# A change to a kernel

A Trainium2 kernel in raw Bass. Each change is traced through the code before it is run; then its result is given, and at the end why.

## The inputs

From the reference program:

~~~python
kernel_name = 'mk_macaron_d1_jaxref_r8_c8e553'
~~~

The reference program's inputs, by name, type and shape:

~~~text
L0_attn_x: float32 [4, 1024, 128]
L0_attn_W_disp: float32 [128, 256]
L0_attn_W_val: float32 [128, 128]
L0_attn_rel_pos_emb: float32 [64, 16]
L0_attn_W_strain: float32 [16, 16]
L0_attn_W_pos: float32 [16, 16]
L0_attn_W_bond: float32 [16, 1]
L0_attn_W_dmg: float32 [16, 16]
L0_attn_b_dmg: float32 [16]
L0_attn_W_dmg_out: float32 [16, 1]
L0_attn_b_dmg_out: float32 [1]
L0_attn_W_cproj: float32 [128, 128]
L0_ffn_rms_w: float32 [128]
L0_ffn_gate_w: float32 [8, 128]
L0_ffn_W1: float32 [8, 128, 512]
L0_ffn_b1: float32 [8, 512]
L0_ffn_W2: float32 [8, 512, 128]
L0_ffn_b2: float32 [8, 128]
~~~

## The kernel

This version passes the check below. Parts that the changes do not touch are left out, as marked.

~~~python
import concourse.bass as bass
from concourse import mybir
from contextlib import ExitStack
def prog(nc, x, W_disp, W_val, rel_pos_emb, W_strain, W_pos, W_bond, W_dmg, b_dmg, W_dmg_out,
         b_dmg_out, W_cproj, rms_w, gate_w, W1, b1, W2, b2, out):
    fp32 = mybir.dt.float32
    i32 = mybir.dt.int32
    u32 = mybir.dt.uint32
    ALU = mybir.AluOpType
    ACT = mybir.ActivationFunctionType
    AX = mybir.AxisListType
    B, T, D = x.shape
    HORIZON, BD = rel_pos_emb.shape
    H = W_disp.shape[1] // BD
    HS = D // H
    P = 128
    TILES = B * T // P
    TB = T // P
    HH = P // BD
    HALVES = H // HH
    BANK = 512
    NB = T // BANK
    OFFS = 16
    GROUPS = HORIZON // OFFS
    PAD = 16
    LTW = GROUPS * T + HORIZON
    KEYS = 64
    BANDW = KEYS + HORIZON
    LN_EPS = 1e-5
    RMS_EPS = 1e-6
    E, _, FF = W1.shape
    FC = FF // P
    UNROLL = 8
    EARLY = TILES - TB
    HALF = TILES // 2
    FIRST = (0, HALF, 0, EARLY)
    COUNT = (HALF, HALF, EARLY, TB)
    SORTED = (TILES + 2 * (E - 1), TILES + 2 * (E - 1))
    ROWS0 = (0, HALF + E - 1, 0, EARLY + E - 1)
    SORTED_ROWS = (TILES + 2 * E) * P
    KNOWN = HALF + E
    LEAD = 4
    MADE, MOMENTS_AT, ROOTS_AT, APPLY_AT = 31, (37, 39), 41, 43
    NUMERATORS, CPROJ = (8, 10), (10, 12)
    ADD_X, TURN, GATE, SHIFT, RANK, ROUTE = (11, 13), 14, 15, 16, 17, 18
    SCATTER_LATE = 22
    ADD_EARLY = 37
    NORMS = (((0, 1, 2, 3),), ((0, 1), (2, 3)), ((0, 1, 2), (3,)))
    UNITS = 2 * B
    QUADS = 16
    SKEWS = 16
    ctx = ExitStack()
    with ctx:
        def sb(name, shape, dt=fp32):
            return ctx.enter_context(nc.sbuf_tensor(name, shape, dt))
        def pb(name, cols):
            return ctx.enter_context(nc.psum_tensor(name, [P, cols], fp32))
        def sem(name):
            return ctx.enter_context(nc.semaphore(name))
        def window(first, dims):
            return bass.AP(tensor=first.tensor, offset=first.offset, ap=[first.ap[0]] + dims)
        X = sb("X", [P, TILES, D])
        YT = sb("YT", [P, B * T])
        A = [sb(f"A{i}", [P, 4, T]) for i in range(4)]
        DQ, BQ = A[0:2], A[2:4]
        DPAD = [sb(f"DPAD{i}", [P, PAD + T]) for i in range(2)]
        DNOW = [sb(f"DNOW{i}", [P, 4 + T]) for i in range(2)]
        SPAD = sb("SPAD", [P, PAD + T])
        LTF = [sb("LT0", [P, LTW]), sb("LT1", [P, LTW])]
        LT = [lt[:, 0:GROUPS * T].rearrange("p (g t) -> p g t", g=GROUPS) for lt in LTF]
        R = sb("R", [P, 4 * T + 4 * HH * HORIZON + 2 * 2 * HH * BANDW])
        assert R.shape[1] >= 2 * E * FF + UNROLL * (D + 1)
        SPAREAT = 2 * E * FF
        SPARE = R[:, SPAREAT:SPAREAT + UNROLL * (D + 1)]
        SPAREN = SPARE.rearrange("p (n d) -> p n d", d=D + 1)
        LTSF = R[:, 0:GROUPS * T]
        LTS = LTSF.rearrange("p (g s) -> p g s", g=GROUPS)
        WT = [R[:, GROUPS * T + i * HH * HORIZON:GROUPS * T + (i + 1) * HH * HORIZON].rearrange(
            "p (g j k) -> p g j k", g=HH // 2, k=2) for i in range(4)]
        BWAT = GROUPS * T + 4 * HH * HORIZON
        BWF = [R[:, BWAT + i * 2 * HH * BANDW:BWAT + (i + 1) * 2 * HH * BANDW].rearrange(
            "p (i c) -> p i c", i=2) for i in range(2)]
        BW = [bw.rearrange("p i (g c k) -> p i g c k", g=HH // 2, k=2) for bw in BWF]
        LTS_BW = [R[:, i * 2 * HH * BANDW:(i + 1) * 2 * HH * BANDW].rearrange("p (i c) -> p i c", i=2)
                  for i in range(2)]
        VGAP = 48
        VF = sb("V", [P, TB * 4 * VGAP])
        assert VF.shape[1] >= HH * BANDW
        V = VF[:, :].rearrange("p (n q c) -> p n q c", n=TB, q=4)
        RD = sb("RD", [P, T])
        SPREAD = RD[:, :].rearrange("p (n j h) -> p n j h", j=OFFS, h=HH)
        M4 = sb("M4", [P, GROUPS, TB, HH])
        M8 = sb("M8", [P, TB, HH])
        UID = LTF[0][:, 0:TILES * (D + 1)].rearrange("p (n d) -> p n d", d=D + 1)
        U = UID[:, :, 0:D]
        YG = LTF[1][:, 0:TILES * D].rearrange("p (n d) -> p n d", d=D)
        AF = [A[i // 2][:, 2 * (i % 2):2 * (i % 2) + 2, :].rearrange("p i t -> p (i t)") for i in range(8)]
# ... lines 98 to 100 left out
        UT = [[AF[2][:, 0:T], AF[3][:, 0:T]], [DNOW[1][:, 0:T], AF[6][:, T:2 * T]]]
        GTAT = (0, 8 * HALF * E, 0, 8 * EARLY * E)
        GT = [[AF[5][:, GTAT[g] + i * COUNT[g] * E:GTAT[g] + (i + 1) * COUNT[g] * E].rearrange(
            "p (n e) -> p n e", e=E) for i in range(8)] for g in range(4)]
        XS = [AF[4][:, i * (D + 1):(i + 1) * (D + 1)] for i in range(UNROLL)]
        XST = [AF[6][:, i * P:(i + 1) * P] for i in range(2)]
        HB = [AF[7][:, i * FF:(i + 1) * FF] for i in range(2)]
        HS_ = [[AF[0][:, i * FF:(i + 1) * FF] for i in range(2)],
# ... lines 109 to 111 left out
        YB = [AF[6][:, (2 + i) * D:(3 + i) * D] for i in range(4)]
        STAT = AF[4][:, 1040:1040 + 6 * TILES].rearrange("p (k n) -> p k n", k=6)
        POS = AF[4][:, 1232:1264].bitcast(u32)
        SCORE = AF[4][:, 1264:1296]
        SMALL = AF[4][:, 1296:1344].rearrange("p (k e) -> p k e", k=6)
        CNTI = AF[4][:, 1344:1352].bitcast(i32)
        EIDF = AF[4][:, 1352:1400]
        EID = AF[4][:, 1400:1448].bitcast(i32)
        PARTS = AF[4][:, 1448:1496].rearrange("p (n k) -> p n k", k=6)
        STEP = AF[4][:, 1448:1496]
        ARG = AF[4][:, 1496:1528]
        MOMENTS = AF[4][:, 1920:1984].rearrange("p (n k) -> p n k", k=2)
        ROOT, BIAS = AF[4][:, 1984:2016], AF[4][:, 2016:2048]
        MARKS = [AF[7][:, 0:KNOWN * E], AF[7][:, KNOWN * E:2 * KNOWN * E], AF[5][:, GTAT[3]:GTAT[3] + (EARLY + E) * E],
                 AF[4][:, 1792:1792 + (TB + E) * E]]
        ONES = AF[4][:, 1536:1536 + P]
        TRI = AF[4][:, 1664:1664 + P]
        COLS = sb("COLS", [P, E + 1 + E * FC])
        B1C = COLS[:, E + 1:E + 1 + E * FC]
        GATEW = sb("GATEW", [P, E])
        GATEC = sb("GATEC", [P, E])
        IT = sb("IT", [P, 4], i32)
        ITF = sb("ITF", [P, 4])
        COL = sb("COL", [P, 128])
        CMASK = sb("CMASK", [P, HORIZON + 48])
        IDENT = sb("IDENT", [P, P])
        SELROW = sb("SELROW", [P, P])
        WSEL = sb("WSEL", [P, 2, 4, 32])
        BDMG = sb("BDMG", [P, 1])
        BOUTH = sb("BOUTH", [P, 1])
        PCOL = sb("PCOL", [P, HORIZON])
        G0 = sb("G0", [P, 2])
        F = sb("F", [P, HALVES, 2, P])
        WVAL = sb("WVAL", [P, D])
        WC = sb("WC", [P, HALVES, D])
        scratch = AF[0].bitcast(i32)
        COLI = scratch[:, 0:128]
        COLSI = scratch[:, 128:256]
        COLBI = scratch[:, 256:384]
        CMI = scratch[:, 384:384 + HORIZON + 48]
        COLH = AF[1][:, 0:128]
        COLB = AF[1][:, 128:256]
        WDISP = AF[7][:, T:T + HALVES * P]
        WDT = AF[7][:, T + 2 * P:T + 4 * P].rearrange("p (h c) -> p h c", h=HALVES)
        BDW = AF[7][:, T + 4 * P:T + 6 * P].rearrange("p (k c) -> p k c", k=2)
        ROWS = AF[6][0:E + 1 + E * FC, T:T + D]
        WREP = AF[6][:, T + 128:T + 160].rearrange("p (k c) -> p k c", k=2)
        REL = AF[6][0:HORIZON, T + 160:T + 176]
        RELT = AF[6][0:BD, T + 176:T + 240]
        WPOS = AF[6][0:BD, T + 240:T + 256]
        WPOSR = AF[6][0:BD, T + 256:T + 384].rearrange("p (h c) -> p h c", h=HH)
        WCOL = AF[6][:, T + 384:T + 386]
        BOUT = AF[6][:, T + 386:T + 387]
        CT = pb("CT", T)
        ACC = [pb("ACC0", T), pb("ACC1", T)]
        SP, SD, SB = CT, ACC[0], ACC[1]
        MX = [pb("MX0", BANK), pb("MX1", BANK)]
        XT = [[MX[k][:, 0:P] for k in range(2)], [ACC[0][:, k * BANK:k * BANK + P] for k in range(2)]]
        DOWN = [ACC[1][:, k * BANK:k * BANK + D] for k in range(2)]
        LOGITS = [CT[:, 0:HALF * E], CT[:, BANK:BANK + HALF * E], CT[:, 0:EARLY * E], MX[0][:, 0:TB * E]]
        RANKS = [MX[1][:, 0:2 * HALF * E], MX[0][:, 0:2 * HALF * E], CT[:, BANK:BANK + 2 * EARLY * E], MX[1][:, 0:2 * TB * E]]
        xs_d = nc.dram_tensor("sorted_tokens", (SORTED_ROWS, D + 1), fp32, kind="Internal").ap()
        ys_d = nc.dram_tensor("expert_outputs", (B * T + UNROLL * P, D), fp32, kind="Internal").ap()
        flat_d = nc.dram_tensor("exponentials", (P, LTW), fp32, kind="Internal").ap()
        band_d = nc.dram_tensor("band", (TB, P, HH * BANDW), fp32, kind="Internal").ap()
        x_loaded = [sem(f"x_loaded{b}") for b in range(B)]
        w_loaded = sem("w_loaded")
        pool_const = sem("pool_const")
        dve_const = sem("dve_const")
        pe_const = sem("pe_const")
        consts_ready = sem("consts_ready")
        weights_ready = sem("weights_ready")
        yt_ready = sem("yt_ready")
# ... lines 185 to 220 left out
        w1_ready = sem("w1_ready")
# ... lines 222 to 264 left out
        def known(u):
            return isinstance(u, int)
        def lag(m):
            return OFFS * (m // 4) + m % 4
        def negated(m):
            return m % 4 == 3
        def columns(m, half):
            return slice(max(lag(m), half * BANK), (half + 1) * BANK)
        def later(sem_name, engine, ph, i, c, back):
            if ph > 0 or not isinstance(i, int) or UNROLL * i + c - back >= 0:
                engine.wait_ge(sem_name, ph * SORTED[0] + UNROLL * i + c - back + 1)
        def slots(engine, slot):
            for i in (0, None, *range(KNOWN // UNROLL, (SORTED[0] + UNROLL - 1) // UNROLL)):
                held = {}
                if i is None:
                    with engine.Fori(1, KNOWN // UNROLL) as i:
                        for c in range(1, UNROLL + 1):
                            slot(i, c, held)
                else:
                    for c in range(1 if i else -2, UNROLL + 1):
                        slot(i, c, held)
        def inside(ph, i, c):
            return not isinstance(i, int) or 0 <= UNROLL * i + c < SORTED[ph]
        def stored(ph, k):
            return ph * ((SORTED[0] + 3 - k) // 4)
        def expert_of(engine, ph, i, t, held):
            if t not in held:
                held[t] = engine.value_load(EID[0:1, bass.ds(UNROLL * i + t, 1)], min_val=0, max_val=E - 1)
            return held[t]
        def norm_group(r, g):
            return sum(len(groups) for groups in NORMS[0:r]) + g + 1
        def wt_slot(v, n):
            return YT[:, (n - 4) * BANK:(n - 3) * BANK].rearrange("p (g j k) -> p g j k", g=HH // 2, k=2) \
                if v == UNITS - 1 and n >= 4 else WT[n % 4]
        def band_slot(v, n):
            return LTS_BW[n - 2] if v == UNITS - 1 and n >= 2 else BWF[n % 2]
# ... lines 301 to 321 left out
        def load_tile(queue, ph, i, c):
            queue.dma_start(XS[c], xs_d[(UNROLL * i + c) * P:(UNROLL * i + c + 1) * P, :]).then_inc(x_arrived[c], 16)
        block = ctx.enter_context(nc.Block())
        WL = 16 * (1 + 5 * HH + 4 + 2 * HH)
        @block.sync
        def _(sp):
# ... lines 328 to 336 left out
            def clear_sorted():
                sp.dma_start(xs_d.rearrange("(g p n) d -> p g (n d)", p=P, n=UNROLL),
                             SPARE.unsqueeze(1).broadcast_to([P, SORTED_ROWS // P // UNROLL, UNROLL * (D + 1)])
                             ).then_inc(xs_cleared, 16)
            def load_experts(ph):
                sp.dma_start(W1F[ph].rearrange("p (e f) -> p e f", e=E), W1.rearrange("e d f -> d e f")
                             ).then_inc(ffn_loaded, 16)
                w2 = W2F[ph].rearrange("p (e c d) -> p e c d", e=E, c=FC)
                for e in range(E):
                    sp.dma_start(w2[:, e, :, :], W2[e].rearrange("(c f) d -> f c d", c=FC)).then_inc(ffn_loaded, 16)
            def load_biases(ph):
                sp.dma_start(B2S[ph][:, 0:E * D], b2.rearrange("e d -> (e d)").partition_broadcast(P)
                             ).then_inc(ffn_loaded, 16)
            clear_sorted()
            load_experts(0)
            load_biases(0)
            sp.dma_start(WDISP, W_disp).then_inc(w_loaded, 16)
            for h in range(HH):
                rows = slice(h * BD, (h + 1) * BD)
                sp.dma_start(WREP[rows, 0, :], W_strain).then_inc(w_loaded, 16)
                sp.dma_start(WREP[rows, 1, :], W_dmg).then_inc(w_loaded, 16)
                sp.dma_start(WCOL[rows, 0:1], W_bond).then_inc(w_loaded, 16)
                sp.dma_start(WCOL[rows, 1:2], W_dmg_out).then_inc(w_loaded, 16)
                sp.dma_start(BDMG[rows, :], b_dmg.unsqueeze(1)).then_inc(w_loaded, 16)
            sp.dma_start(REL, rel_pos_emb).then_inc(w_loaded, 16)
            sp.dma_start(WPOS, W_pos).then_inc(w_loaded, 16)
            sp.dma_start(WVAL[:, :], W_val).then_inc(w_loaded, 16)
            sp.dma_start(BOUT, b_dmg_out.partition_broadcast(P)).then_inc(w_loaded, 16)
            sp.wait_ge(dve_const, 4)
            for hh in range(HALVES):
                for h in range(HH):
                    row = 32 * (h % 4) + 16 * (h // 4)
                    first = (hh * HH + h) * HS
                    sp.dma_start(WC[row:row + HS, hh, :], W_cproj[first:first + HS, :]).then_inc(w_loaded, 16)
            def load_outputs(ph, b):
                sp.dma_start(YG[:, b * TB:(b + 1) * TB, :],
                             ys_d[b * T:(b + 1) * T, :].rearrange("(n p) d -> p n d", p=P)).then_inc(y_loaded[b], 16)
# ... lines 374 to 397 left out
            def skew(v, hh):
                sp.wait_ge(exp_done, v + 1)
                if v > 0:
                    sp.wait_ge(lts_turned, TB * v)
                sp.dma_start(flat_d, LTF[hh][:, :]).then_inc(flat_written, 16)
                sp.wait_ge(flat_written, 16 * (v + 1))
                skewed_rows = bass.AP(tensor=flat_d.tensor, offset=0,
                                      ap=[[HH * LTW + 1, OFFS], [LTW, HH], [T + OFFS, GROUPS], [1, T]])
                sp.dma_start(LTS, skewed_rows).then_inc(skewed, 16)
            def store(b):
                sp.wait_ge(ffn_added, B + b + 1)
                sp.dma_start(out[b].rearrange("(n p) d -> p n d", p=P),
                             X[:, b * TB:(b + 1) * TB, :]).then_inc(out_stored, 16)
# ... lines 411 to 445 left out
        def _(pool):
# ... lines 447 to 455 left out
            def scale(r, batches):
                for b in batches:
                    pool.wait_ge(norm_biased, norm_group(r, [b in bs for bs in NORMS[r]].index(True)))
                    for n in range(b * TB, (b + 1) * TB):
                        if n % 2 or (r, b) == (2, B - 1):
                            last = pool.tensor_scalar(U[:, n, :], X[:, n, :], ROOT[:, n:n + 1], BIAS[:, n:n + 1],
                                                      ALU.mult, ALU.add)
                    last.then_inc(pool_scaled, 1)
            def scatter_ready(g):
                if g != 1:
                    scale(2 * (g // 2), range(B) if g == 0 else range(B - 1) if g == 2 else (B - 1,))
                if g in (0, 2):
                    pool.iota(UID[:, :, D:D + 1].bitcast(i32), [[P, TILES]], base=0, channel_multiplier=1
                              ).then_inc(numbered, 1)
                    pool.wait_ge(numbered, g // 2 + 1)
                    pool.wait_ge(xs_cleared, 16 * (g // 2 + 1))
                pool.wait_ge(route_ready, g + 1)
                pool.wait_ge(act_scaled, (B // 2, B, B + len(NORMS[1]) + B - 1, B + len(NORMS[1]) + B - 1)[g])
                pool.wait_ge(pool_scaled, (B, B, 2 * B - 1, 2 * B)[g])
            def scatter(g, first, last):
                for n in range(FIRST[g] + first, FIRST[g] + last):
                    pool.indirect_dma_start(
                        out=xs_d, out_offset=bass.IndirectOffsetOnAxis(POS[:, n:n + 1], 0),
                        in_=UID[:, n, :], in_offset=None).then_inc(scattered[g], 16)
            def outputs(ph, first, last):
                for t in range(first, last):
                    pool.wait_ge(y_ready, SORTED[0] * ph + t + 1)
                    pool.indirect_dma_start(
                        out=ys_d, out_offset=bass.IndirectOffsetOnAxis(XS[t % UNROLL][:, D:D + 1].bitcast(u32), 0),
                        in_=YB[t % 4], in_offset=None).then_inc(y_stored[t % 4], 16)
# ... lines 486 to 519 left out
        def _(act):
            def apply_norm(r, b):
                act.wait_ge(norm_biased, norm_group(r, [b in batches for batches in NORMS[r]].index(True)))
                for n in range(b * TB, (b + 1) * TB, 1 if r == 1 else 2):
                    last = act.activation(U[:, n, :], X[:, n, :], ACT.Identity, bias=BIAS[:, n:n + 1],
                                          scale=ROOT[:, n:n + 1])
                last.then_inc(act_scaled, 1)
            def evacuate(ph, b):
                act.wait_ge(u_transposed, 2 * B * ph + b + 1)
                if b >= 2:
                    act.wait_ge(gate_logits, B * ph + b - 1)
                if ph == 1 and b == B - 1:
                    for half in range(2):
                        last = act.activation(UT[1][b % 2][:, half * BANK:(half + 1) * BANK], MX[half][:, :], ACT.Copy)
                    last.then_inc(u_evacuated, 1)
                else:
                    act.activation(UT[ph][b % 2], ACC[b % 2][:, :], ACT.Copy).then_inc(u_evacuated, 1)
            def gate_exponentials(g):
                act.wait_ge(gate_shifted, g + 1)
                act.activation(GT[g][1], GT[g][1], ACT.Exp).then_inc(gate_exp, 1)
            def expert(ph, i, c, held):
                if inside(ph, i, c + 2):
                    e = expert_of(act, ph, i, c + 2, held)
                    later(up_done, act, ph, i, c + 2, 2)
                    act.activation(W1C[ph][(c + 2) % 2], W1F[ph][:, bass.ds(e * FF, FF)], ACT.Copy).then_inc(w1_ready, 1)
                if inside(ph, i, c + 1):
                    later(biased, act, ph, i, c + 1, 0)
                    later(down_done, act, ph, i, c + 1, 2)
                    act.activation(HS_[ph][(c + 1) % 2], HB[(c + 1) % 2], ACT.Silu).then_inc(silu_done, 1)
            for b in range(B):
                evacuate(0, b)
            for b in range(B):
                apply_norm(0, b)
            gate_exponentials(0)
            gate_exponentials(1)
            act.wait_ge(eid_ready, 2)
            act.wait_ge(ffn_loaded, 16 * (E + 2))
            def slot(i, c, held):
                expert(0, i, c, held)
                if isinstance(i, int) and UNROLL * i + c == APPLY_AT:
                    for g in (0, 1):
                        act.wait_ge(scattered[g], 16 * COUNT[g])
                    apply_norm(1, 0)
            slots(act, slot)
            act.wait_ge(consts_ready, 1)
            def tokens(b):
                act.wait_ge(u_transposed, B + b + 1)
                act.activation(YT[:, b * T:(b + 1) * T], ACC[b % 2][:, :], ACT.Copy).then_inc(yt_ready, 1)
            for batches in NORMS[1]:
                if batches[0]:
                    apply_norm(1, batches[0])
                for b in batches:
                    tokens(b)
            act.wait_ge(weights_ready, 6)
            act.activation(G0[:, 0:1], BDMG[:, :], ACT.Gelu).then_inc(g0_ready, 1)
            act.activation(G0[:, 1:2], PCOL[:, HORIZON - 1:HORIZON], ACT.Gelu).then_inc(g0_ready, 1)
            def gelu_damage(u, m):
                act.wait_ge(diff_d, QUADS * u + m + 1)
                quad = DQ[m % 2][:, 0:3 if m == 0 else 4, lag(m):T]
                act.activation(quad, quad, ACT.Gelu, bias=BDMG[:, :], scale=-1.0 if negated(m) else 1.0
                               ).then_inc(gelu_d, 1)
            def gelu_bond(u, m):
                act.wait_ge(diff_b, QUADS * u + m + 1)
                quad = BQ[m % 2][:, 0:3 if m == 0 else 4, lag(m):T]
                act.activation(quad, quad, ACT.Gelu).then_inc(gelu_b, 1)
            def damage(u, hh, jg):
                act.wait_ge(d_used, QUADS * u + 4 * jg + 4)
                if jg == 0 and not (known(u) and u < 2):
                    act.wait_ge(skewed, SKEWS * (u - 1))
                    act.wait_ge(den_done, 2 * (u - 1))
                act.activation(LT[hh][:, jg, :], SD[:, :], ACT.Tanh, bias=BOUTH[:, :], scale=0.5
                               ).then_inc(tanh_done, 1)
            def exponentials(v, hh):
                act.wait_ge(shifted, 2 * v + 2)
                act.activation(LT[hh][:, :, :], LT[hh][:, :, :], ACT.Exp).then_inc(exp_done, 1)
            def unit(u, hh, v):
                for m in range(QUADS):
                    gelu_damage(u, m)
                    gelu_bond(u, m)
                    if m % 4 == 3:
                        damage(u, hh, m // 4)
                    if m == 2 and v is not None:
                        exponentials(v, 1 - hh)
# ... lines 603 to 628 left out
        def _(dve):
            dve.memset(WC[:, :, :], 0.0).then_inc(dve_const, 1)
            dve.memset(VF[:, :], 0.0).then_inc(dve_const, 1)
            dve.memset(LTF[0][:, TILES * (D + 1):LTW], 0.0).then_inc(dve_const, 1)
            dve.memset(LTF[1][:, GROUPS * T:LTW], 0.0).then_inc(dve_const, 1)
            done = [4]
            def step(ins):
                ins.then_inc(dve_const, 1)
                done[0] += 1
                dve.wait_ge(dve_const, done[0])
            dve.wait_ge(pool_const, 5)
            step(dve.tensor_copy(ITF[:, 3:4], IT[:, 0:1]))
            step(dve.tensor_copy(COL[:, :], COLI))
            dve.tensor_scalar(IDENT[:, :], COL[:, :], ITF[:, 3:4], None, ALU.is_equal).then_inc(consts_ffn, 1)
            dve.wait_ge(consts_ffn, 1)
            dve.wait_ge(pe_const, 1)
            dve.tensor_copy(COLS[:, :], MX[0][:, 0:E + 1 + E * FC]).then_inc(weights_ready, 1)
            dve.wait_ge(weights_ready, 1)
            dve.tensor_scalar(GATEW[:, :], COLS[:, 0:E], COLS[:, E:E + 1], None, ALU.mult
                              ).then_inc(weights_ready, 1)
            dve.memset(ONES, 1.0).then_inc(ones_ready, 1)
            dve.wait_ge(weights_ready, 2)
            dve.wait_ge(gate_summed, 1)
            dve.scalar_tensor_tensor(GATEC[:, :], MX[0][:, 64:64 + E], -1.0 / D, GATEW[:, :], ALU.mult, ALU.add
                                     ).then_inc(gate_centred, 1)
            def attention_constants():
                dve.wait_ge(w_loaded, WL)
                step(dve.tensor_scalar(BOUTH[:, :], BOUT, 0.5, None, ALU.mult))
                step(dve.memset(DPAD[0][:, 0:PAD], 0.0))
                step(dve.memset(DPAD[1][:, 0:PAD], 0.0))
                step(dve.memset(SPAD[:, 0:PAD], 0.0))
                step(dve.tensor_scalar(IT[:, 1:2], IT[:, 0:1], 3, None, ALU.logical_shift_right))
                step(dve.tensor_copy(ITF[:, 0:1], IT[:, 1:2]))
                step(dve.tensor_scalar(IT[:, 3:4], IT[:, 0:1], 7, None, ALU.bitwise_and))
                step(dve.tensor_copy(ITF[:, 1:2], IT[:, 3:4]))
                step(dve.tensor_scalar(IT[:, 3:4], IT[:, 0:1], 4, None, ALU.logical_shift_right))
                step(dve.tensor_copy(ITF[:, 2:3], IT[:, 3:4]))
                step(dve.tensor_copy(COLH, COLSI))
                step(dve.tensor_copy(COLB, COLBI))
                step(dve.tensor_copy(CMASK[:, :], CMI))
                step(dve.tensor_scalar(CMASK[:, :], CMASK[:, :], ITF[:, 0:1], -1e30, ALU.is_lt, ALU.mult))
                step(dve.tensor_scalar(SELROW[:, :], COLH, ITF[:, 1:2], None, ALU.is_equal))
                for kind in range(2):
                    for k in range(4):
                        step(dve.tensor_scalar(WSEL[:, kind, k, :], COL[:, 0:32], -8.0 * k, ITF[:, 2:3],
                                               ALU.add, ALU.is_equal))
                        step(dve.tensor_scalar(WSEL[:, kind, k, :], WSEL[:, kind, k, :], WCOL[:, kind:kind + 1],
                                               None, ALU.mult))
                step(dve.tensor_scalar(COLB, COLB, ITF[:, 2:3], None, ALU.is_equal))
                for kind in range(2):
                    step(dve.tensor_tensor(BDW[:, kind, :].rearrange("p (h c) -> p h c", c=BD),
                                           COLB.rearrange("p (h c) -> p h c", c=BD),
                                           WREP[:, kind, :].unsqueeze(1).broadcast_to([P, HH, BD]), ALU.mult))
                dve.tensor_copy(WPOSR, WPOS.unsqueeze(1).broadcast_to([BD, HH, BD])).then_inc(consts_ready, 1)
            def weights_turned():
                dve.wait_ge(pe_const, 2)
                dve.tensor_copy(RELT, ACC[0][0:BD, 0:HORIZON]).then_inc(weights_ready, 1)
                dve.wait_ge(pe_const, 3)
                dve.tensor_copy(WDT.rearrange("p h c -> p (h c)"), ACC[0][:, BANK:BANK + HALVES * P]
                                ).then_inc(weights_ready, 1)
            def weights_made():
                dve.wait_ge(pe_const, 4)
                dve.tensor_copy(PCOL[:, :], ACC[0][:, 0:HORIZON]).then_inc(weights_ready, 1)
                dve.wait_ge(pe_const, 5)
                dve.tensor_copy(F[:, :, :, :].rearrange("p h k c -> p (h k c)"), ACC[0][:, BANK:2 * BANK]
                                ).then_inc(weights_ready, 1)
            def moments(r, b):
                n = B * r + b + 1
                for t in range(TB):
                    last = dve.bn_stats(PARTS[:, t, :], X[:, b * TB + t, :])
                last.then_inc(norm_parts, 1)
                dve.wait_ge(norm_parts, n)
                for t in range(TB):
                    last = dve.bn_aggr(MOMENTS[:, b * TB + t, :], PARTS[:, t, :])
                last.then_inc(norm_moments, 1)
                dve.wait_ge(norm_moments, n)
            def roots(r, g, rms):
                n = norm_group(r, g)
                first, last = NORMS[r][g][0] * TB, (NORMS[r][g][-1] + 1) * TB
                arg, root, bias = (x[:, first:last] for x in (ARG, ROOT, BIAS))
                step_ = STEP[:, 0:last - first]
                slope, base = (1.0 + RMS_EPS, RMS_EPS * LN_EPS) if rms else (1.0, LN_EPS)
                dve.tensor_scalar(arg, MOMENTS[:, first:last, 1], slope, base, ALU.mult, ALU.add).then_inc(norm_args, 1)
                dve.wait_ge(norm_args, n)
                bits = root.bitcast(i32)
                dve.tensor_scalar(bits, arg.bitcast(i32), 1, None, ALU.logical_shift_right).then_inc(norm_roots, 1)
                dve.wait_ge(norm_roots, 2 * n - 1)
                dve.tensor_scalar(bits, bits, -1.0, float(0x5f3759df), ALU.mult, ALU.add).then_inc(norm_roots, 1)
                dve.wait_ge(norm_roots, 2 * n)
                k = 9 * (n - 1)
                for i in range(3):
                    dve.tensor_tensor(step_, root, root, ALU.mult).then_inc(norm_newton, 1)
                    dve.wait_ge(norm_newton, k + 3 * i + 1)
                    dve.scalar_tensor_tensor(step_, step_, -0.5, arg, ALU.mult, ALU.mult).then_inc(norm_newton, 1)
                    dve.wait_ge(norm_newton, k + 3 * i + 2)
                    dve.scalar_tensor_tensor(root, step_, 1.5, root, ALU.add, ALU.mult).then_inc(norm_newton, 1)
                    dve.wait_ge(norm_newton, k + 3 * i + 3)
                dve.scalar_tensor_tensor(bias, MOMENTS[:, first:last, 0], -1.0, root, ALU.mult, ALU.mult
                                         ).then_inc(norm_biased, 1)
            def apply(g):
                b = NORMS[1][g][1]
                dve.wait_ge(norm_biased, norm_group(1, g))
                for n in range(b * TB, (b + 1) * TB):
                    last = dve.tensor_scalar(U[:, n, :], X[:, n, :], ROOT[:, n:n + 1], BIAS[:, n:n + 1],
                                             ALU.mult, ALU.add)
                last.then_inc(dve_scaled, 1)
            routed = [0]
            def rstep(ins):
                ins.then_inc(route_steps, 1)
                routed[0] += 1
                dve.wait_ge(route_steps, routed[0])
            def spread(table, n):
                return table.unsqueeze(2).broadcast_to([P, n, E])
            def route_shift(g):
# ... lines 743 to 752 left out
                dve.wait_ge(norm_biased, norm_group(*((0, 0), (0, 0), (2, 0), (2, 1))[g]))
                dve.tensor_tensor(GT[g][1], GT[g][0], spread(ROOT[:, cols], n), ALU.mult).then_inc(gate_shifted, 1)
            def route_pick(g):
                n, cols, gt = COUNT[g], slice(FIRST[g], FIRST[g] + COUNT[g]), GT[g]
                rstep(dve.tensor_scalar(gt[2], gt[0], 0.0, -16.0, ALU.is_ge, ALU.mult))
                rstep(dve.tensor_tensor(gt[2], gt[2], COL[:, 0:E].unsqueeze(1).broadcast_to([P, n, E]), ALU.add))
                rstep(dve.tensor_reduce(STAT[:, 1, cols], gt[2], AX.X, ALU.min))
                dve.tensor_tensor(gt[3], gt[2], spread(STAT[:, 1, cols], n), ALU.is_equal).then_inc(onehot_ready, 1)
                dve.wait_ge(onehot_ready, g + 1)
            def route_score(g):
                cols, gt = slice(FIRST[g], FIRST[g] + COUNT[g]), GT[g]
                dve.wait_ge(gate_exp, g + 1)
                rstep(dve.tensor_reduce(STAT[:, 2, cols], gt[1], AX.X, ALU.add))
                rstep(dve.reciprocal(STAT[:, 3, cols], STAT[:, 2, cols]))
                rstep(dve.tensor_scalar(SCORE[:, cols], STAT[:, 3, cols], 0.5, None, ALU.mult))
            def route_sums(g):
                n, gt = COUNT[g], GT[g]
                dve.wait_ge(ranks_done, g + 1)
                rstep(dve.tensor_copy(gt[4], RANKS[g][:, n * E:2 * n * E].rearrange("p (n e) -> p n e", e=E)))
                src, dst, reach = 4, 5, 1
                while reach < n:
                    dve.tensor_copy(gt[dst][:, 0:reach, :], gt[src][:, 0:reach, :])
                    rstep(dve.tensor_tensor(gt[dst][:, reach:n, :], gt[src][:, reach:n, :],
                                            gt[src][:, 0:n - reach, :], ALU.add))
                    src, dst, reach = dst, (6 if dst == 5 else 5), 2 * reach
                return src
# ... lines 779 to 790 left out
            def route_places(g, src, ends):
                n, cols, gt = COUNT[g], slice(FIRST[g], FIRST[g] + COUNT[g]), GT[g]
                before = RANKS[g][:, 0:n * E].rearrange("p (n e) -> p n e", e=E)
                rstep(dve.tensor_tensor(SMALL[:, 4, :], ends, SMALL[:, 0, :], ALU.subtract))
                rstep(dve.tensor_scalar(SMALL[:, 5, :], SMALL[:, 4, :], float(P), float(ROWS0[g] * P),
                                        ALU.mult, ALU.add))
                rstep(dve.tensor_tensor(gt[7], gt[src], gt[4], ALU.subtract))
                rstep(dve.tensor_tensor(gt[7], gt[7], before, ALU.add))
                rstep(dve.tensor_tensor(gt[7], gt[7], SMALL[:, 5, :].unsqueeze(1).broadcast_to([P, n, E]), ALU.add))
                rstep(dve.tensor_tensor(gt[7], gt[7], gt[3], ALU.mult))
                rstep(dve.tensor_reduce(STAT[:, 0, cols], gt[7], AX.X, ALU.add))
                dve.tensor_copy(POS[:, cols], STAT[:, 0, cols]).then_inc(route_ready, 1)
            def route_experts(g, ends):
                k = COUNT[g] + E - 1
                tiles = slice(ROWS0[g], ROWS0[g] + k)
                marks = MARKS[g][:, 0:k * E].rearrange("p (k e) -> p k e", e=E)
                rstep(dve.tensor_tensor(marks, COL[:, 0:k].unsqueeze(2).broadcast_to([P, k, E]),
                                        ends.unsqueeze(1).broadcast_to([P, k, E]), ALU.is_ge))
                rstep(dve.tensor_reduce(EIDF[:, tiles], marks, AX.X, ALU.add))
                dve.tensor_scalar(EID[:, tiles], EIDF[:, tiles], float(E - 1), None, ALU.min).then_inc(eid_ready, 1)
                dve.wait_ge(eid_ready, g + 1)
            def route(g):
                route_shift(g)
                if g == 2:
                    task(2, 0, UNITS - 1, B - 1)
                route_pick(g)
                src = route_sums(g)
                ends = route_ends(g, src)
                route_places(g, src, ends)
                route_experts(g, ends)
                route_score(g)
            def expert(ph, i, c, held):
                if inside(ph, i, c + 2):
                    k = (c + 2) % 2
                    later(x_turned, dve, ph, i, c + 2, 0)
                    later(up_done, dve, ph, i, c + 2, 2)
                    dve.tensor_scalar(XST[k], XT[ph][k], COLS[:, E:E + 1], None, ALU.mult).then_inc(xt_ready, 1)
                if inside(ph, i, c + 1):
                    k = (c + 1) % 2
                    e = expert_of(dve, ph, i, c + 1, held)
                    later(up_done, dve, ph, i, c + 1, 0)
                    later(silu_done, dve, ph, i, c + 1, 2)
                    dve.tensor_tensor(HB[k].rearrange("p (f t) -> p f t", t=P),
                                      CT[:, k * BANK:(k + 1) * BANK].rearrange("p (f t) -> p f t", t=P),
                                      B1C[:, bass.ds(e * FC, FC)].unsqueeze(2).broadcast_to([P, FC, P]),
                                      ALU.add).then_inc(biased, 1)
                if inside(ph, i, c + 2) and (c < UNROLL or ph > 0):
                    expert_of(dve, ph, i, c + 2, held)
                if inside(ph, i, c):
                    k = c % 4
                    e = expert_of(dve, ph, i, c, held)
                    later(down_done, dve, ph, i, c, 0)
                    if ph > 0 or not isinstance(i, int) or UNROLL * i + c - 4 >= 0:
                        dve.wait_ge(y_stored[k], 16 * (stored(ph, k) + 2 * i + c // 4))
                    dve.tensor_tensor(YB[k], DOWN[c % 2], B2S[ph][:, bass.ds(e * D, D)], ALU.add).then_inc(y_ready, 1)
            def add_outputs(ph, first, last):
                for n in range(first, last):
                    if n % TB == 0:
                        dve.wait_ge(y_loaded[n // TB], 16 * (ph + 1))
                    added = dve.scalar_tensor_tensor(X[:, n, :], YG[:, n, :], SCORE[:, n:n + 1], X[:, n, :],
                                                     ALU.mult, ALU.add)
                    if n % TB == TB - 1:
                        added.then_inc(ffn_added, 1)
            def copy_damage(u, hh, half):
                dve.wait_ge(damage_proj_done, 2 * u + half + 1)
                if not (known(u) and u < 2):
                    dve.wait_ge(diff_d, QUADS * (u - 1))
                at = PAD + half * BANK
                bank = MX[half] if known(u) and u == 0 else MX[1]
                dve.tensor_copy(DNOW[hh][:, at - PAD + 2:at - PAD + 2 + BANK], bank[:, :])
                dve.tensor_copy(DPAD[hh][:, at:at + BANK], bank[:, :]).then_inc(dpad_ready, 1)
            def copy_bond(u):
                dve.wait_ge(bond_proj_done, u + 1)
                dve.tensor_copy(SPAD[:, PAD:PAD + T], SP[:, :]).then_inc(spad_ready, 1)
                dve.wait_ge(spad_ready, u + 1)
            def difference(u, m):
                if not (known(u) and u == 0 and m < 2):
                    dve.wait_ge(b_used, QUADS * u + m - 1)
                lo = lag(m)
                for i in range(3 if m == 0 else 4):
                    back = 4 * (3 - i)
                    j = lo + back
                    last = dve.scalar_tensor_tensor(
                        BQ[m % 2][:, i, lo:T], SPAD[:, PAD - back:PAD - back + T - lo],
                        PCOL[:, HORIZON - 1 - j:HORIZON - j], SP[:, lo:T], ALU.add, ALU.subtract)
                last.then_inc(diff_b, 1)
            def logits(u, hh, jg):
                dve.wait_ge(tanh_done, 4 * u + jg + 1)
                dve.wait_ge(b_used, QUADS * u + 4 * jg + 4)
                dve.scalar_tensor_tensor(LT[hh][:, jg, :], LT[hh][:, jg, :], -5.0, SB[:, :], ALU.mult, ALU.add
                                         ).then_inc(logits_ready, 1)
            def maxima(u, jg, half):
                dve.wait_ge(max_turned, 8 * u + 2 * jg + half + 1)
                bank = MX[0] if jg == 2 else MX[half]
                dve.tensor_reduce(M4[:, jg, half * 4:half * 4 + 4, :],
                                  bank[:, :].rearrange("p (n j h) -> p n h j", n=4, h=HH), AX.X, ALU.max
                                  ).then_inc(max_part, 1)
            def out_rows(v, half):
                dve.wait_ge(num_done, 4 * v + 2 * half + 2)
                dve.wait_ge(recip_done, 2 * v + half + 1)
                cols = slice(half * BANK, (half + 1) * BANK)
                dve.tensor_tensor(RD[:, cols], MX[half][:, :], RD[:, cols], ALU.mult).then_inc(o_ready, 1)
            def add_x(v, vb, half):
                dve.wait_ge(cproj_done, 2 * v + half + 1)
                first = vb * TB + half * TB // 2
                xs = X[:, first:first + TB // 2, :]
                dve.tensor_tensor(xs, xs, MX[half][:, :].rearrange("p (n d) -> p n d", d=D), ALU.add
                                  ).then_inc(x_added, 1)
# ... lines 899 to 948 left out
                    if m in (13, 14):
                        maxima(u, 2, m - 13)
                if v is not None:
                    if m == 14:
                        out_rows(v, 1)
                    if m == 15:
                        add_x(v, vb, 1)
            def unit(u, hh, v, vb, v2, vb2, nxt):
                copy_bond(u)
                difference(u, 0)
                if v2 is not None:
                    task(15, 1 - hh, v2, vb2)
                for m in range(1, QUADS):
                    if m % 4 == 1 and m > 1:
                        logits(u, hh, m // 4 - 1)
                    if m == 1 and v is not None:
                        logits(v, 1 - hh, 3)
                    difference(u, m)
                    task(m - 1, hh, v, vb, u, nxt)
            for g, batches in enumerate(NORMS[0]):
                for b in batches:
                    dve.wait_ge(x_loaded[b], 16)
                    moments(0, b)
                roots(0, g, True)
            route(0)
            attention_constants()
            route(1)
            dve.wait_ge(ffn_loaded, 16 * (E + 2))
            def slot(i, c, held):
                expert(0, i, c, held)
                if not isinstance(i, int):
                    return
                t = UNROLL * i + c
                if t == 1:
                    weights_turned()
                if t == 3:
                    weights_made()
                if t >= MADE:
                    add_outputs(0, min(HALF, 3 * (t - MADE)), min(HALF, 3 * (t - MADE) + 3))
                if t in MOMENTS_AT:
                    b = MOMENTS_AT.index(t)
                    dve.wait_ge(ffn_added, b + 1)
                    moments(1, b)
                if t == ROOTS_AT:
                    roots(1, 0, False)
                if t == APPLY_AT:
                    for g in (0, 1):
                        dve.wait_ge(scattered[g], 16 * COUNT[g])
                    apply(0)
            slots(dve, slot)
            for b in NORMS[1][1]:
                add_outputs(0, b * TB, (b + 1) * TB)
# ... lines 1001 to 1020 left out
            task(1, 0, UNITS - 1, B - 1)
            route(2)
            for m in range(3, 10):
                task(m, 0, UNITS - 1, B - 1)
# ... lines 1025 to 1055 left out
        def _(pe):
# ... lines 1057 to 1063 left out
            def weights_turned():
                pe.wait_ge(consts_ready, 1)
                pe.wait_ge(w_loaded, WL)
                pe.transpose(ACC[0][0:BD, 0:HORIZON], REL[:, :], IDENT[0:HORIZON, 0:HORIZON]).then_inc(pe_const, 1)
                for hh in range(HALVES):
                    last = pe.transpose(ACC[0][:, BANK + hh * P:BANK + (hh + 1) * P], WDISP[:, hh * P:(hh + 1) * P],
                                        IDENT[:, :])
                last.then_inc(pe_const, 1)
            def weights_made():
                pe.wait_ge(weights_ready, 4)
                pe.matmul(ACC[0][:, 0:HORIZON], WPOSR[:, :, :].rearrange("p h c -> p (h c)"), RELT[:, :],
                          start=True, stop=True).then_inc(pe_const, 1)
                for hh in range(HALVES):
                    for kind in range(2):
                        col = BANK + (2 * hh + kind) * P
                        last = pe.matmul(ACC[0][:, col:col + P], WDT[:, hh, :], BDW[:, 1 - kind, :],
                                         start=True, stop=True)
                last.then_inc(pe_const, 1)
# ... lines 1082 to 1093 left out
            def gate_matmuls(ph, b, g):
                pe.wait_ge(u_evacuated, B * ph + b + 1)
                for n in range(TB):
                    at = (b * TB + n - FIRST[g]) * E
                    last = pe.matmul(LOGITS[g][:, at:at + E], UT[ph][b % 2][:, n * P:(n + 1) * P], GATEC[:, :],
                                     start=True, stop=True)
                last.then_inc(gate_logits, 1)
            def ranks(g):
                n = COUNT[g] * E
                pe.wait_ge(onehot_ready, g + 1)
                onehot = GT[g][3].rearrange("p n e -> p (n e)")
                pe.matmul(RANKS[g][:, 0:n], TRI, onehot, start=True, stop=True)
                pe.matmul(RANKS[g][:, n:2 * n], ONES, onehot, start=True, stop=True).then_inc(ranks_done, 1)
            def expert(ph, i, c, held):
                if inside(ph, i, c + 2):
                    k = (c + 2) % 2
                    pe.wait_ge(x_arrived[(c + 2) % UNROLL],
                               16 * (ph * ((SORTED[0] + UNROLL - 1 - (c + 2) % UNROLL) // UNROLL) + i + (c + 2) // UNROLL + 1))
                    later(xt_ready, pe, ph, i, c + 2, 2)
                    pe.transpose(XT[ph][k], XS[(c + 2) % UNROLL][:, 0:D], IDENT[:, :]).then_inc(x_turned, 1)
                if inside(ph, i, c + 1):
                    k = (c + 1) % 2
                    later(xt_ready, pe, ph, i, c + 1, 0)
                    later(w1_ready, pe, ph, i, c + 1, 0)
                    later(biased, pe, ph, i, c + 1, 2)
                    for f in range(FC):
                        last = pe.matmul(CT[:, k * BANK + f * P:k * BANK + (f + 1) * P], W1C[ph][k][:, f * P:(f + 1) * P],
                                         XST[k], start=True, stop=True)
                    last.then_inc(up_done, 1)
                if inside(ph, i, c):
                    k = c % 2
                    e = expert_of(pe, ph, i, c, held)
                    later(silu_done, pe, ph, i, c, 0)
                    later(y_ready, pe, ph, i, c, 2)
                    for f in range(FC):
                        last = pe.matmul(DOWN[k], HS_[ph][k][:, f * P:(f + 1) * P],
                                         W2F[ph][:, bass.ds(e * FF + f * D, D)],
                                         start=(f == 0), stop=(f == FC - 1))
                    last.then_inc(down_done, 1)
            turn(0, 0)
            for b in range(1, B):
                if b >= 2:
                    pe.wait_ge(u_evacuated, b - 1)
                turn(0, b)
                gate_matmuls(0, b - 1, (b - 1) // 2)
            ranks(0)
            gate_matmuls(0, B - 1, 1)
            ranks(1)
            pe.wait_ge(eid_ready, 2)
            pe.wait_ge(ffn_loaded, 16 * (E + 2))
            def slot(i, c, held):
                expert(0, i, c, held)
                if isinstance(i, int) and UNROLL * i + c == 1:
                    weights_turned()
                if isinstance(i, int) and UNROLL * i + c == 3:
                    weights_made()
            slots(pe, slot)
            pe.wait_ge(weights_ready, 6)
            pe.wait_ge(y_ready, SORTED[0])
            def damage_half(u, b, hh, half):
                bank = MX[half] if known(u) and u == 0 else MX[1]
                pe.matmul(bank[:, :], F[:, hh, 0, :], YT[:, b * T + half * BANK:b * T + (half + 1) * BANK],
                          start=True, stop=True).then_inc(damage_proj_done, 1)
            def bond(u, b, hh):
                if not (known(u) and u == 0):
                    pe.wait_ge(diff_b, QUADS * u)
                for half in range(NB):
                    last = pe.matmul(SP[:, half * BANK:(half + 1) * BANK], F[:, hh, 1, :],
                                     YT[:, b * T + half * BANK:b * T + (half + 1) * BANK], start=True, stop=True)
                last.then_inc(bond_proj_done, 1)
            def reduce(m, kind, quad, sums):
                k = m % 4
                for half in range(NB):
                    cols = columns(m, half)
                    for q in range(4):
                        if m == 0 and q == 0:
                            src = G0[:, 1 - kind:2 - kind].broadcast_to([P, BANK])
                        else:
                            src = quad[:, 3 - q, cols]
                        last = pe.matmul(sums[32 * q:32 * q + 32, cols], WSEL[:, kind, k, :], src,
                                         start=(k == 0), stop=(k == 3), tile_position=(0, 32 * q),
                                         skip_group_check=True)
                return last
            def reduce_damage(u, m):
                if m % 4 == 0 and not (known(u) and u == 0 and m == 0):
                    pe.wait_ge(tanh_done, 4 * u + m // 4)
                pe.wait_ge(gelu_d, QUADS * u + m + 1)
                reduce(m, 1, DQ[m % 2], SD).then_inc(d_used, 1)
            def reduce_bond(u, m):
                if m % 4 == 0 and not (known(u) and u == 0 and m == 0):
                    pe.wait_ge(logits_ready, 4 * u + m // 4)
                pe.wait_ge(gelu_b, QUADS * u + m + 1)
                if m % 4 == 3:
                    at = 48 - OFFS * (m // 4)
                    pe.matmul(SB[:, 0:HORIZON], IDENT[:, :], CMASK[:, at:at + HORIZON],
                              start=False, stop=False, skip_group_check=True)
                reduce(m, 0, BQ[m % 2], SB).then_inc(b_used, 1)
            def turn_logits(u, hh, jg, half):
                if half == 0:
                    pe.wait_ge(logits_ready, 4 * u + jg + 1)
                bank = MX[0] if jg == 2 else MX[half]
                for i in range(4):
                    tok = (4 * half + i) * P
                    last = pe.transpose(bank[:, i * P:(i + 1) * P], LT[hh][:, jg, tok:tok + P], IDENT[:, :])
                last.then_inc(max_turned, 1)
            def spread_max(v):
                pe.wait_ge(max_done, v + 1)
                for half in range(2):
                    for i in range(4):
                        last = pe.matmul(MX[half][:, i * P:(i + 1) * P],
                                         SPREAD[:, 4 * half + i, :, :].rearrange("p j h -> p (j h)"),
                                         IDENT[:, :], start=True, stop=True)
                    last.then_inc(max_spread, 1)
            def values(v, vb, hh):
                for blk in range(TB):
                    last = pe.matmul(MX[0][:, blk * 64:blk * 64 + 64], YT[:, vb * T + blk * P:vb * T + (blk + 1) * P],
                                     WVAL[:, hh * 64:hh * 64 + 64], start=True, stop=True)
                last.then_inc(v_done, 1)
            def denominators(v, hh, half):
                for g in range(GROUPS):
                    last = pe.matmul(MX[half][:, :], SELROW[:, :], LT[hh][:, g, half * BANK:(half + 1) * BANK],
                                     start=(g == 0), stop=(g == GROUPS - 1))
                last.then_inc(den_done, 1)
            def turn_skewed(v, blk):
                for g in range(GROUPS):
                    last = pe.transpose(MX[blk % 2][:, g * P:(g + 1) * P], LTS[:, g, blk * P:(blk + 1) * P],
                                        IDENT[:, :])
                last.then_inc(lts_turned, 1)
# ... lines 1222 to 1225 left out
                def strip(i, z, r, q, bank, at, first, width, start):
                    blk = 2 * c + i
                    keys = slice(z * KEYS, (z + 1) * KEYS)
                    return pe.matmul(MX[bank][32 * q:32 * q + 32, at:at + width],
                                     V[keys, blk, q, 16 * r:16 * r + 32],
                                     bands[keys, i, 2 * r + q // 2, first:first + width, q % 2],
                                     start=start, stop=False, tile_position=(z * KEYS, 32 * q),
                                     skip_group_check=True)
# ... lines 1234 to 1250 left out
            def cproj(v, hh, half):
                pe.wait_ge(o_ready, 2 * v + half + 1)
                for i in range(4):
                    tok = (4 * half + i) * P
                    last = pe.matmul(MX[half][:, i * P:(i + 1) * P], RD[:, tok:tok + P], WC[:, hh, :],
                                     start=True, stop=True)
                last.then_inc(cproj_done, 1)
# ... lines 1258 to 1337 left out
            def unit(u, hh, v, vb, nxt):
                for m in range(QUADS):
                    if m == QUADS - 1 and nxt is not None:
                        bond(u + 1, nxt, 1 - hh)
                    reduce_damage(u, m)
                    piece(m, hh, v, vb, u, nxt)
                    reduce_bond(u, m)
# ... lines 1345 to 1391 left out
_INS = ['L0_attn_x', 'L0_attn_W_disp', 'L0_attn_W_val', 'L0_attn_rel_pos_emb', 'L0_attn_W_strain', 'L0_attn_W_pos', 'L0_attn_W_bond', 'L0_attn_W_dmg', 'L0_attn_b_dmg', 'L0_attn_W_dmg_out', 'L0_attn_b_dmg_out', 'L0_attn_W_cproj', 'L0_ffn_rms_w', 'L0_ffn_gate_w', 'L0_ffn_W1', 'L0_ffn_b1', 'L0_ffn_W2', 'L0_ffn_b2']
_OUTS = [((4, 1024, 128), 'float32')]
def kernel(**inputs):
# ... lines 1395 to 1400 left out
    for name in _INS:
        a = _np.ascontiguousarray(inputs[name])
        arrays[f"in_{name}_dram"] = a
        args.append(nc.dram_tensor(f"in_{name}_dram", a.shape, _mybir.dt.from_np(a.dtype), kind="ExternalInput").ap())
    for i, (shape, dtype) in enumerate(_OUTS):
        dt = _mybir.dt.from_np(_np.dtype(dtype))
        args.append(nc.dram_tensor(f"out_{i}_dram", shape, dt, kind="ExternalOutput").ap())
# ... lines 1408 to 1412 left out
~~~

## The check

Each version is built for the chip and then run in the instruction-level simulator with its race detector on. The run must end, and the outputs must be finite and agree with the reference within bounds. A version can fail by a data race, a semaphore race, a deadlock, NaN or inf, wrong values, a read of memory that it has not written, or a refusal by the build. The simulator fills memory that was never written with NaN and refuses most reads of bytes that still belong to an earlier tile.

## Change 1, to the kernel above

~~~diff
--- before.py
+++ after.py
@@ -553,6 +553,7 @@
             gate_exponentials(0)
             gate_exponentials(1)
             act.wait_ge(eid_ready, 2)
+            act.wait_ge(consts_ready, 1)
             act.wait_ge(ffn_loaded, 16 * (E + 2))
             def slot(i, c, held):
                 expert(0, i, c, held)
@@ -652,8 +653,6 @@
             dve.scalar_tensor_tensor(GATEC[:, :], MX[0][:, 64:64 + E], -1.0 / D, GATEW[:, :], ALU.mult, ALU.add
                                      ).then_inc(gate_centred, 1)
             def attention_constants():
-                dve.wait_ge(w_loaded, WL)
-                step(dve.tensor_scalar(BOUTH[:, :], BOUT, 0.5, None, ALU.mult))
                 step(dve.memset(DPAD[0][:, 0:PAD], 0.0))
                 step(dve.memset(DPAD[1][:, 0:PAD], 0.0))
                 step(dve.memset(SPAD[:, 0:PAD], 0.0))
@@ -672,9 +671,12 @@
                     for k in range(4):
                         step(dve.tensor_scalar(WSEL[:, kind, k, :], COL[:, 0:32], -8.0 * k, ITF[:, 2:3],
                                                ALU.add, ALU.is_equal))
-                        step(dve.tensor_scalar(WSEL[:, kind, k, :], WSEL[:, kind, k, :], WCOL[:, kind:kind + 1],
-                                               None, ALU.mult))
                 step(dve.tensor_scalar(COLB, COLB, ITF[:, 2:3], None, ALU.is_equal))
+                dve.wait_ge(w_loaded, WL)
+                dve.tensor_scalar(BOUTH[:, :], BOUT, 0.5, None, ALU.mult)
+                for kind in range(2):
+                    wsel = WSEL[:, kind, :, :].rearrange("p k c -> p (k c)")
+                    step(dve.tensor_scalar(wsel, wsel, WCOL[:, kind:kind + 1], None, ALU.mult))
                 for kind in range(2):
                     step(dve.tensor_tensor(BDW[:, kind, :].rearrange("p (h c) -> p h c", c=BD),
                                            COLB.rearrange("p (h c) -> p h c", c=BD),
@@ -971,8 +973,8 @@
                     moments(0, b)
                 roots(0, g, True)
             route(0)
+            route(1)
             attention_constants()
-            route(1)
             dve.wait_ge(ffn_loaded, 16 * (E + 2))
             def slot(i, c, held):
                 expert(0, i, c, held)
@@ -1140,6 +1142,7 @@
             gate_matmuls(0, B - 1, 1)
             ranks(1)
             pe.wait_ge(eid_ready, 2)
+            pe.wait_ge(consts_ready, 1)
             pe.wait_ge(ffn_loaded, 16 * (E + 2))
             def slot(i, c, held):
                 expert(0, i, c, held)
~~~

### Trace

1. The hunks in order:
   - Act gains `act.wait_ge(consts_ready, 1)` between its `eid_ready` and `ffn_loaded` waits.
   - `attention_constants` loses its leading `w_loaded` wait and the stepped `BOUTH` write.
   - In its body, the eight per-slice `WCOL` multiplies become two over `[P, 128]`. The `w_loaded` wait and an uncounted `BOUTH` write now stand after the `COLB` compare.
   - `route(1)` now runs before `attention_constants()`.
   - PE gains `pe.wait_ge(consts_ready, 1)` after `eid_ready`.

2. Does anything before the moved `w_loaded` wait read loaded weights? The earlier steps read `IT`, `ITF`, `COL`, `COLSI`, `COLBI`, `CMI` and what they write themselves, all of which come from iota or DVE: the iota outputs are covered by `dve.wait_ge(pool_const, 5)`, DVE's own writes by its steps. The readers of `BOUT`, `WCOL`, `WREP` and `WPOS` all follow the wait. WL counts WDISP, 5*HH small loads, REL, WPOS, WVAL, BOUT and the 2*HH WC rows: with HH = 8 that is 16*(1+40+4+16), so only the full total passes. This closes.

3. Is the merged multiply the same arithmetic? `WSEL` is `[P, 2, 4, 32]`, so `WSEL[:, kind, :, :]` is 128 contiguous columns, and "p k c -> p (k c)" is legal. The scalar `WCOL[:, kind:kind+1]` was the same for all four k. Input and output coincide exactly, so no shifted overlap arises. The compares that wrote `WSEL` were each stepped, with `dve.wait_ge(dve_const, done[0])`. The same values result.

4. Does the uncounted `BOUTH` write spoil the `dve_const` counts? It neither increments nor advances `done[0]`, so the next step still waits for its own number. The count starts at 4, for the four memsets, and `sp.wait_ge(dve_const, 4)` is the only printed outside wait. Fewer steps later do not touch it.

5. Can Act read `BOUTH` before it is written? Its reader is `damage`, long after `act.wait_ge(consts_ready, 1)`. The increment is on the `WPOSR` copy, after four further DVE steps (two `wsel`, two `BDW`), and the Trainium skill gives VectorE as a strict FIFO queue. Each step waits for an instruction issued after `BOUTH` to complete. `BOUTH` has no DVE reader here either. The read is ordered.

6. The real exposure is the scratch. `COLI`, `COLSI`, `COLBI` and `CMI` sit in AF[0] columns 0 to about 496, and `COLH`, `COLB` in AF[1] 0:256. `HS_[0]` is AF[0][i*FF], so Act's first `Silu` into `HS_[0][0]` overwrites `COLI` and `COLSI`. Formerly `eid_ready` 2 came after the constants; now it comes before them. Does Act still wait? Its `slots(act, slot)`, with every `W1C[0]` and `HS_[0]` write, comes after the new `consts_ready` wait. That semaphore fires on the last instruction of `attention_constants`, whose scratch readers were all stepped. Wherever the unprinted `W1C` lies, it is behind this wait too.

7. Other writers: XS loads go to AF[4]; DVE's `XST` is AF[6] 0:256 and `YB` AF[6] 256:768, below T = 1024 where WREP, WCOL and BOUT lie. `HB` begins after the constants on the same queue, and only T and up in AF[7] holds `WDISP` and `BDW`. `UT[0]` is AF[2] and AF[3]. Pool's printed work writes U, DRAM and the UID numbers. No clash on the printed lines.

8. Does `route(1)` need anything from the constants? It reads `COL[:, 0:E]`, made early with a step, GT[1] in AF[5], `MARKS[1]` in AF[7] 192:384 and RANKS[1] in MX[0]. PE supplies logits and ranks with no `consts_ready` wait before them in the printed order. `route_shift`, `route_ends` and `turn` are partly left out.

9. Deadlock? DVE: route(0), route(1), then WL, then `consts_ready`. Route(1) needs `gate_logits`, `ranks_done` 2 and `gate_exp` 2, which PE and Act issue before their new waits. WL needs SP loads, gated only by `dve_const` 4 on printed lines. After that PE and Act proceed. No cycle.

10. PSUM: `attention_constants` touches none. PE's expert transposes into MX start after `eid_ready` 2, which follows the last `RANKS[1]` read in `route_places(1)`; `route_score` reads only SBUF. No bank conflict is added.

11. PE's new wait is redundant with `weights_turned` and harmless: a monotone semaphore with one increment, which three waits may meet.

12. No fault is found. The riskiest access is `HS_[0]` over the iota scratch, closed by `act.wait_ge(consts_ready, 1)`. The forecast is a pass, with residual doubt on the left-out lines.

Verdict before the run: it passes the check (chance of passing: 89 in 100).

### Result

The version passed the check.

## Why change 1 passed

A near version failed with a data race:

~~~text
RaceCondition: Single-core race (core 0)
WRITE(A0) without proper synchronization with prior op WRITE(A0) which is Activation instruction #23, but this WRITE is only synchronized with Activation instructions through #22.
Prior Instruction I-1606 : ACT Activation out=[dt.float32@A0_set+2048:[[4096, 128], [1, 512]]] in=[dt.float32@R_set:R[Activation_tmp_1604][[10240, 128], [1, 512]], 0, 1, 0] func=ActivationFunctionType.Copy  update:S[w1_ready]++1
Current Instruction I-4097 : DVE TensorCopy wait:S[dve_const]>=15 out=[dt.float32@A0_set+2048:[[4096, 128], [1, 128]]] in=[dt.int32@A0_set+128:[[4096, 128], [1, 128]]]  update:S[dve_const]++1
~~~

From that version to this one:

~~~diff
--- before.py
+++ after.py
@@ -554,4 +554,5 @@
             gate_exponentials(1)
             act.wait_ge(eid_ready, 2)
+            act.wait_ge(consts_ready, 1)
             act.wait_ge(ffn_loaded, 16 * (E + 2))
             def slot(i, c, held):
@@ -1142,4 +1143,5 @@
             ranks(1)
             pe.wait_ge(eid_ready, 2)
+            pe.wait_ge(consts_ready, 1)
             pe.wait_ge(ffn_loaded, 16 * (E + 2))
             def slot(i, c, held):
~~~

The easiest break is over the constants' scratch in A0, at `COLH`. Moving `route(1)` ahead of `attention_constants()` lets `eid_ready` reach 2 before the constants are built. That count was Act's gate into the expert slots. In the kernel before the change the constants preceded `route(1)` on DVE, so `act.wait_ge(eid_ready, 2)` covered them.

The near version lacks both added waits. In its message I-1606 is Act's `W1C[ph][(c + 2) % 2]` copy, 512 columns at A0+2048 with `update:S[w1_ready]++1`. A0+2048 is the start of AF[1], where `COLH = AF[1][:, 0:128]` lies. I-4097 is `step(dve.tensor_copy(COLH, COLSI))`: it reads A0+128 and waits for `dve_const` 15. That count agrees: four memsets, two early steps, then nine steps in `attention_constants`. Nothing ordered the two writes.

`act.wait_ge(consts_ready, 1)` closes it. The single printed increment is on the `WPOSR` copy, the last instruction of `attention_constants`, after stepped readers of the scratch. Act's first copy into AF[1] and its later `Silu` into AF[0] both stand behind it. The deciding rule is in the code and the message: different engines need a semaphore between accesses to the same bytes when at least one of them is a write. The Trainium skill's architecture page says the same of unsynchronised engines. The near version also lacks the PE wait; the message does not show that it was needed.

On a chip. No chip run of this version is shown, and a pass in the simulator leaves that open.

The trace in hindsight. The forecast was right. Step 6 decided it: it put the scratch behind Act's new wait and covered `W1C`, "Wherever the unprinted `W1C` lies"; the message places that buffer at A0+2048, over `COLH`. But steps 6 and 12 name the wrong access as the exposure: the `Silu` into `HS_[0]` already waits for `biased`, which DVE raises only after `attention_constants`, while the first `W1C` copy has no such wait. 

Step 11 is false twice. "redundant with `weights_turned`": that wait comes only at t == 1 after `expert`, so on the printed lines the new one alone holds PE's first two transposes into `XT[0]` until the constants are built; from the first up matmul on, `later(xt_ready, ...)` already waits for DVE work that follows the constants. "three waits may meet": four printed waits use `consts_ready`, two on Act and two on PE. 

Steps 7 and 8 rested partly on left-out lines (`route_shift`, `route_ends`, `turn`). The run finds no race or deadlock there in the simulator.

To carry over. When a change reorders producers on one engine so that a semaphore another engine waits on fires earlier, list the earlier work that the wait also covered, and check that shared scratch still has a wait on its last user.
